# A change to a kernel

A Trainium2 kernel in raw Bass. Each change is traced through the code before it is run; then its result is given, and at the end why.

## The kernel

This version passes the check below. Parts that the changes do not touch are left out, as marked.

~~~python
import concourse.bass as bass
from concourse import mybir
from contextlib import ExitStack
F32 = mybir.dt.float32
F32R = mybir.dt.float32r
I32 = mybir.dt.int32
ALU = mybir.AluOpType
ACT = mybir.ActivationFunctionType
AX = mybir.AxisListType
P = 128
B, S, D = 8, 512, 512
KT = D // P
TT = S // P
H, DH = 16, 64
HP = H // 2
FF = 2048
NS, E = 16, 16
# ... lines 18 to 21 left out
def plain(ap):
    return ap.bitcast(F32)
# ... lines 24 to 26 left out
class Memory:
    def __init__(self, nc, stage, whole, taken=None):
        self.nc, self.stage, self.whole, self.taken = nc, stage, whole, taken
    def sbuf(self, name, shape, dtype=F32):
        return self.stage.enter_context(self.nc.sbuf_tensor(name, shape, dtype))
    def bank(self, name):
        return self.stage.enter_context(self.nc.psum_tensor(name, [P, 512], F32))
    def sem(self, name):
        if self.taken is None:
            return self.whole.enter_context(self.nc.semaphore(name))
        self.taken.append(self.nc.alloc_semaphore(name=name))
        return self.taken[-1]
# ... lines 39 to 55 left out
    for part, t in enumerate(place):
        for j in range(2):
            sp.dma_start(plain(t[:, 2 * j:2 * j + 2, :]), xnT_d[part, 2 * pair + j, :, k::2, tok]).then_inc(arrival, 16)
def keep_piece(sp, place, t_d, pair, i, stored):
    k, tok = i // TT, slice(i % TT * P, (i % TT + 1) * P)
    for part, t in enumerate(reversed(place)):
        sp.dma_start(t_d[pair, :, :, part, k, tok].rearrange("w p s -> p w s"), plain(t[:, :, :])).then_inc(stored, 16)
def sum_piece(nc, place):
    total, rest = (plain(t[:, :, :]) for t in place)
    b11, b21, b12, b22 = (plain(place[0][:, j, :]) for j in range(4))
# ... lines 66 to 70 left out
def factor_piece(nc, place):
    b11, b21, b12, b22 = (plain(place[0][:, j, :]) for j in range(4))
    nc.gpsimd.tensor_tensor(b22, b22, b11, ALU.subtract)
    nc.gpsimd.drain()
    nc.gpsimd.tensor_tensor(b21, b21, b22, ALU.subtract)
    nc.gpsimd.drain()
    nc.gpsimd.tensor_copy(place[1][:, :, :], plain(place[0][:, :, :]))
    nc.gpsimd.drain()
# ... lines 79 to 85 stand in the diff
        x_v = I["x"].rearrange("b (t p) d -> b p t d", p=P)
        x1_v = x1_d.rearrange("b (t p) d -> b p t d", p=P)
# ... lines 88 to 152 left out
        wo_in = [mem.sem(f"wo_in{k}") for k in range(2)]
        x1_out = whole.enter_context(nc.semaphore("x1_out"))
        xres_in, xnT_out = mem.sem("xres_in"), mem.sem("xnT_out")
# ... lines 156 to 162 left out
        scores, hi_probs, probs, low_probs, heads_out, inv_ready, heads_taken, o_done, out_ready, x_added = (
# ... lines 164 to 183 left out
        with nc.Block() as block:
            @block.sync
            def _(sp):
# ... lines 187 to 229 left out
                for b in range(B):
# ... lines 231 to 234 left out
                    for n in pieces_of(b):
# ... lines 236 to 239 left out
                        sp.wait_ge(xnT_out, 64 * (n // 8 + 1))
                        load_piece(sp, piece_place, xnT_d, n // 8, n % 8, piece_in)
                    if b + 2 < B:
                        following(b + 2)
                    if pieces_of(b):
# ... lines 245 to 251 stand in the diff
                sp.wait_ge(xnT_out, B * 32)
                sp.wait_ge(piece_out, PIECES * 32)
            @block.tensor
            def _(pe):
# ... lines 256 to 311 left out
                def maxima(b, i):
# ... lines 313 to 321 left out
                    for t in range(TT):
                        rows = slice(t * P, (t + 1) * P)
                        for odd in range(2):
                            half = halves[odd]
# ... lines 326 to 448 left out
            def _(act):
# ... lines 450 to 515 left out
                for b in range(B):
# ... lines 517 to 527 left out
                    if b + 2 < B:
                        for k in range(KT):
                            high_x(b + 2, k)
# ... lines 531 to 536 stand in the diff
                nc.gpsimd.drain()
                nc.gpsimd.affine_select(out=ident[:, :], in_=ident[:, :], compare_op=ALU.not_equal, fill=1.0,
# ... lines 539 to 590 left out
            def _(dve):
# ... lines 592 to 720 left out
                places = [(slice(0, DH), slice(0, DH)), (slice(DH, 3 * DH), slice(0, P))]
# ... lines 722 to 764 left out
                for b in range(B):
# ... lines 766 to 785 left out
                    if b + 2 < B:
# ... lines 787 to 791 left out
                            variances(range(ROWS))
# ... lines 793 to 798 stand in the diff
def several_blocks(nc, whole, taken, I, ident, gates, many, x1_d):
    with ExitStack() as stage:
        mem = Memory(nc, stage, whole, taken)
        x_v = I["x"].rearrange("b (t p) d -> b p t d", p=P)
        c_v = I["ctx_1024"].rearrange("b (t p) d -> b p t d", p=P)
        x1_v = x1_d.rearrange("b (t p) d -> b p t d", p=P)
# ... lines 805 to 825 left out
        weights_in, rows_in, x1_out = (mem.sem(f"all_{n}") for n in ("weights_in", "rows_in", "x1_out"))
# ... lines 827 to 835 left out
        half = [slice(0, DH), slice(DH, P)]
        with nc.Block() as block:
# ... lines 838 to 856 left out
            def _(pe):
                with pe.If(pe.value_load(many[0:1, 0:1], min_val=0, max_val=1) == 1):
                    pe.wait_ge(weights_in, 96)
                    with pe.Fori(0, B) as b:
                        D, A = b * DVE_N, b * ACT_N
# ... lines 862 to 902 left out
            def _(act):
                with act.If(act.value_load(many[0:1, 0:1], min_val=0, max_val=1) == 1):
                    act.wait_ge(weights_in, 96)
                    with act.Fori(0, B) as b:
                        D, T = b * DVE_N, b * PE_N
# ... lines 908 to 922 left out
            def _(dve):
                with dve.If(dve.value_load(many[0:1, 0:1], min_val=0, max_val=1) == 1):
                    nc.vector.memset(ones[:, :], 1.0)
                    dve.wait_ge(weights_in, 96)
                    with dve.Fori(0, B) as b:
# ... lines 928 to 947 left out
                        for n, (i, odd, t) in enumerate(turns):
# ... lines 949 to 961 left out
                            nc.vector.tensor_copy(acc[half[odd], i, t * P:(t + 1) * P], bank[2][half[odd], 0:P]).then_inc(dve_step, 1)
                        after(dve, pe_step, T + PE_N)
                        for t in range(TT):
                            last = nc.vector.scalar_tensor_tensor(x_rows[:, t, :], bank[4 + t][:, :], gates[:, 0:1], x_rows[:, t, :], ALU.mult, ALU.add)
                        last.then_inc(dve_step, 1)
FFQ = 16
PRODUCTS = ("a11_b11", "a12_b21", "s2_t2", "s1_t1", "s4_b22", "s3_t3", "a22_t4")
# ... lines 969 to 975 stand in the diff
        w2_v = I["L0_xattn_Wff2"].rearrange("(f p) n -> f p n", p=P)
        PAIRS = B // 2
        CHUNKS = FFQ // 2
        HK = KT // 2 * P
        TILES = 2 * TT
        PIECES = 2 * TT
# ... lines 982 to 999 stand in the diff
        raw2 = [mem.sbuf(f"ff_raw_w2_{i}", [P, D]) for i in range(2)]
        UP = [mem.bank(f"ff_up{i}") for i in range(6)]
# ... lines 1002 to 1015 stand in the diff
        bank_read = [p1_kept, a0_made, u2_made, gate1_made, a1_made, u3_made, gate0_made]
# ... lines 1017 to 1023 stand in the diff
        use = lambda n, i: 7 * (n - PLAIN) + i
        up_bank = lambda n, i: UP[use(n, i) % len(UP)]
        chunk_over = lambda g: (g + 1) * TILES
        raw_of = lambda f: raw_ring[f % 2] if f else first_raw
        flat = lambda t: t.rearrange("p k s -> p (k s)")
        piece_no = lambda pair, i: pair * PIECES + i - made_pieces
        last_group, last_chunk = PAIRS * FFQ, PAIRS * CHUNKS
        def group_over(engine, n):
            engine.wait_ge(product[S3_T3 if n < PLAIN else A22_T4], n + 1)
        def sync(sp, slot):
            def load_raw(f):
                for g in range(2):
                    sp.dma_start(raw_ring[f % 2][:, g, :].rearrange("p (k n) -> p k n", k=KT), wff1_block(I, f)[g]).then_inc(raw_in[f % 2], 16)
# ... lines 1037 to 1041 left out
            def load_factor(i, pair):
                b0, b1 = 2 * pair, 2 * pair + 1
                if i == A11_B11:
                    load_quarter(factor[i], b0, 0, factor_in[i])
                elif i == A12_B21:
                    load_quarter(factor[i], b0, 1, factor_in[i])
                elif i == S4_B22:
                    load_quarter(factor[i], b1, 1, factor_in[i])
                else:
                    which = (S1_T1, A22_T4, S3_T3, S2_T2).index(i)
                    sp.dma_start(plain(factor[i][:, :, :, :]), t_d[pair, which]).then_inc(factor_in[i], 16)
# ... lines 1053 to 1056 left out
                sp.dma_start(x_v[2 * pair + i], xs[i][:, :, :]).then_inc(x_out[i], 16)
            def keep_w1(f):
                sp.wait_ge(w1_lo, step_of[f])
                if f < PLAIN:
                    sp.wait_ge(first_lo, 3 * (f + 1))
                sp.dma_start(w1_d[f], plain(w1[ring(f)][:, :, :, :])).then_inc(w1_kept[ring(f)], 16)
            def keep_w2(f):
                sp.wait_ge(w2_lo, f + 1)
                sp.dma_start(w2_d[f], plain(w2[f % 4][:, :, :])).then_inc(w2_kept[f % 4], 16)
            def load_w1_factors(n):
                f = n % FFQ
                group_over(sp, n - 3)
                if n < 2 * FFQ:
                    sp.wait_ge(w1_kept[ring(f)], 16 * (f // 3 + 1))
                if n - 3 < FFQ:
                    sp.wait_ge(w1_kept[ring(n)], 16 * ((n - 3) // 3 + 1))
                sp.dma_start(plain(w1[ring(n)][:, :, :, :]), w1_d[f]).then_inc(w1_in[ring(n)], 16)
            def load_w2_parts(n):
                f = n % FFQ
                sp.wait_ge(down_ready, chunk_over((n - 4) // 2))
                if n < 2 * FFQ:
                    sp.wait_ge(w2_kept[f % 4], 16 * (f // 4 + 1))
                if n - 4 < FFQ:
                    sp.wait_ge(w2_kept[f % 4], 16 * ((n - 4) // 4 + 1))
                sp.dma_start(plain(w2[f % 4][:, :, :]), w2_d[f]).then_inc(w2_in[f % 4], 16)
# ... lines 1082 to 1090 left out
            def turn_over(pair):
# ... lines 1092 to 1094 left out
                for i in range(7):
                    sp.wait_ge(product[i], n + FFQ if i in (A12_B21, S4_B22, S3_T3, A22_T4) else seven(n + FFQ - 1))
# ... lines 1097 to 1104 left out
                    load_w2_parts(n + FFQ + j)
                for i in range(2):
# ... lines 1107 to 1114 stand in the diff
            load_raw(2)
            load_raw2(0)
            load_raw2(1)
            for i in (S2_T2, S1_T1, S3_T3, A22_T4):
                load_factor(i, 0)
            sp.wait_ge(w1_lo, step_of[2])
# ... lines 1121 to 1129 left out
            sp.wait_ge(w1_lo, step_of[1])
# ... lines 1131 to 1146 left out
            for pair in range(1, PAIRS):
                if pair == PAIRS - 1:
                    load_slot(sp, "rows")
                for f in range(FFQ - 3):
# ... lines 1151 to 1153 left out
                            load_w2_parts(pair * FFQ + f + 2 + j)
                    if pair + 1 < PAIRS:
# ... lines 1156 to 1167 stand in the diff
        def tensor(pe, slot):
            def multiply(bank, w, x, start, stop):
                c = 0
                for k in range(2):
                    for a, m in products([w[:, part, k * P:(k + 1) * P] for part in range(2)], [x[:, part, k, :] for part in range(2)]):
                        last = nc.tensor.matmul(bank[:, :], a, m, start=start and c == 0, stop=stop and c == 5)
                        c += 1
                return last
            def arrived(i, pair):
                pe.wait_ge(factor_in[i], 16 * (pair + 1))
            def plain_group(n):
                X, Y, Z = UP[3 * n:3 * n + 3]
                W = w1[ring(n)]
                A = [[W[:, :, 0, :], W[:, :, 1, :]], [a21[:, n, :, :], W[:, :, 6, :]]]
                pe.wait_ge(first_lo, 3 * (n + 1))
                for j, (b, arrival) in enumerate(((factor[A11_B11], factor_in[A11_B11]), (factor[A12_B21], factor_in[A12_B21]))):
                    pe.wait_ge(arrival, 16)
                    one = multiply(Y, A[0][j], b, j == 0, j == 1)
                    two = multiply(X, A[1][j], b, j == 0, j == 1)
                one.then_inc(product[A12_B21], 1)
                two.then_inc(product[A22_T4], 1)
                for j, (b, arrival) in enumerate(((b12, b12_in), (factor[S4_B22], factor_in[S4_B22]))):
                    pe.wait_ge(arrival, 16)
                    one = multiply(Z, A[0][j], b, j == 0, j == 1)
                    two = multiply(DN[n % 2], A[1][j], b, j == 0, j == 1)
                one.then_inc(product[S4_B22], 1)
                two.then_inc(product[S3_T3], 1)
            def group(n):
                pair = n // FFQ
                if pair:
                    pe.wait_ge(w1_in[ring(n)], 16 * ((n - FFQ) // 3 + 1))
                else:
                    pe.wait_ge(w1_lo, step_of[n])
                for i in range(7):
# ... lines 1202 to 1205 left out
                        pe.wait_ge(bank_read[j], before + 1)
                    elif i % 3 == 0:
                        pe.wait_ge(gate0_done, i // 3 + 1)
                    else:
                        pe.wait_ge(u_made, 2 * (i // 3) + 2)
                    multiply(up_bank(n, i), w1[ring(n)][:, :, i, :], factor[i], True, True).then_inc(product[i], 1)
            def down(g, tiles):
                n = 2 * g
                if tiles[0] == 0:
                    pe.wait_ge(u_lo, 2 * n + 4)
                    for j in range(2):
                        if n < FFQ:
                            pe.wait_ge(w2_lo, n + j + 1)
# ... lines 1219 to 1250 left out
            pe.wait_ge(u_made, 2 * last_group)
# ... lines 1252 to 1256 left out
            down(last_chunk - 1, range(2, 5))
            slot.turn_first_rows(pe)
# ... lines 1259 to 1265 stand in the diff
                raw, hi = raw_of(f), w1[ring(f)]
                nc.scalar.copy(hi[:, 0, 0:2, :].rearrange("p i n -> p (i n)"), raw[:, 0, :]).then_inc(a_hi, 1)
                nc.scalar.copy(hi[:, 0, 6, :], raw[:, 1, HK:]).then_inc(a_hi, 1)
                if f < PLAIN:
                    nc.scalar.copy(a21[:, f, 0, :], raw[:, 1, 0:HK]).then_inc(a_hi, 1)
            def high_s(f):
                act.wait_ge(s_made, step_of[f])
                nc.scalar.copy(w1[ring(f)][:, 0, 2:6, :].rearrange("p i n -> p (i n)"), s_sums[:, :]).then_inc(s_hi, 1)
            def high_w2(f):
                act.wait_ge(raw2_in[f % 2], 16 * (f // 2 + 1))
                if f == 3:
                    group_over(act, 1)
                if f >= 4:
                    act.wait_ge(down_ready, chunk_over((f - 4) // 2))
                    act.wait_ge(w2_kept[f % 4], 16 * (f // 4))
                nc.scalar.copy(w2[f % 4][:, 0, :], raw2[f % 2][:, :]).then_inc(w2_hi, 1)
            def silu1(n):
                if n < PLAIN:
                    act.wait_ge(product[S3_T3], n + 1)
# ... lines 1285 to 1288 left out
            def silu0(n):
                if n < PLAIN:
                    act.wait_ge(product[A22_T4], n + 1)
# ... lines 1292 to 1295 left out
            def high_u(n, i):
# ... lines 1297 to 1299 left out
                nc.scalar.copy(u[n % 4][:, i, 0, :], (first, second)[i][n % 2][:, :]).then_inc(u_hi, 1)
            def keep_p1(n):
                act.wait_ge(product[A11_B11], seven(n))
                act.wait_ge(u_made, 2 * (n - 2) + 2)
                nc.scalar.copy(gate0[n % 2][:, :], up_bank(n, A11_B11)[:, :]).then_inc(p1_kept, 1)
# ... lines 1305 to 1313 left out
            def finish(n):
                silu1(n)
# ... lines 1316 to 1322 stand in the diff
            high_w2(0)
# ... lines 1324 to 1361 left out
        def gpsimd(pool):
            tt = nc.gpsimd.tensor_tensor
            def sum_w1(f):
                raw = raw_of(f)
                a11, a12, a21_, a22 = raw[:, 0, 0:HK], raw[:, 0, HK:], raw[:, 1, 0:HK], raw[:, 1, HK:]
                s2, s1, s4, s3 = (s_sums[:, i * HK:(i + 1) * HK] for i in range(4))
                pool.wait_ge(*((raw_in[f % 2], 32 * ((f + 1) // 2)) if f else (first_raw_in, 32)))
# ... lines 1369 to 1371 left out
                tt(s2, s1, a11, ALU.subtract)
                nc.gpsimd.drain()
                tt(s4, a12, s2, ALU.subtract).then_inc(s_made, 1)
            def low_w1(f):
                raw, (hi, lo) = raw_of(f), [w1[ring(f)][:, part] for part in range(2)]
                flat = lambda t: t.rearrange("p i n -> p (i n)")
                if f >= PLAIN:
                    pool.wait_ge(a_hi, a_hi_count(f))
                    tt(flat(lo[:, 0:2, :]), raw[:, 0, :], flat(plain(hi[:, 0:2, :])), ALU.subtract)
                    tt(lo[:, 6, :], raw[:, 1, HK:], plain(hi[:, 6, :]), ALU.subtract)
                nc.gpsimd.drain()
                pool.wait_ge(s_hi, step_of[f])
                tt(flat(lo[:, 2:6, :]), s_sums[:, :], flat(plain(hi[:, 2:6, :])), ALU.subtract).then_inc(w1_lo, 1)
                nc.gpsimd.drain()
            def make_w2(f):
                pool.wait_ge(w2_hi, f + 1)
                tt(w2[f % 4][:, 1, :], raw2[f % 2][:, :], plain(w2[f % 4][:, 0, :]), ALU.subtract).then_inc(w2_lo, 1)
# ... lines 1389 to 1402 left out
            for f in range(3, FFQ):
# ... lines 1404 to 1407 left out
                if 0 <= f - 4 < PIECES and piece_no(1, f - 4) >= 0:
                    make_piece(1, f - 4)
            make_w2(FFQ - 1)
            for pair in range(2, PAIRS):
                for i in range(PIECES):
                    make_piece(pair, i)
        def vector(dve, slot):
            v = nc.vector
            def first_lows(f):
                raw, lo = raw_of(f), w1[ring(f)]
                dve.wait_ge(a_hi, a_hi_count(f))
                v.tensor_tensor(lo[:, 1, 0:2, :].rearrange("p i n -> p (i n)"), raw[:, 0, :], plain(lo[:, 0, 0:2, :]).rearrange("p i n -> p (i n)"), ALU.subtract).then_inc(first_lo, 1)
                v.tensor_tensor(lo[:, 1, 6, :], raw[:, 1, HK:], plain(lo[:, 0, 6, :]), ALU.subtract).then_inc(first_lo, 1)
                v.tensor_tensor(a21[:, f, 1, :], raw[:, 1, 0:HK], plain(a21[:, f, 0, :]), ALU.subtract).then_inc(first_lo, 1)
            def make_gate0(n):
                dve.wait_ge(product[A22_T4], n + 1)
                place = gate0[n % 2][:, :]
                v.tensor_tensor(place, up_bank(n, A22_T4)[:, :], place, ALU.add).then_inc(gate0_made, 1)
            def make_u(n, i):
                dve.wait_ge((gate0_done, gate1_done)[i], n + 1)
                place, s = (first, second)[i][n % 2][:, :], (gate0, gate1)[i][n % 2][:, :]
                v.tensor_tensor(place, s, UP[3 * n + 1 + i][:, :] if n < PLAIN else place, ALU.mult).then_inc(u_made, 1)
            def low_u(n, i):
                dve.wait_ge(u_hi, 2 * n + 2 - i)
                v.tensor_tensor(u[n % 4][:, i, 1, :], (first, second)[i][n % 2][:, :], plain(u[n % 4][:, i, 0, :]), ALU.subtract).then_inc(u_lo, 1)
            def make_a0(n):
                dve.wait_ge(product[A12_B21], n + 1)
# ... lines 1435 to 1465 left out
            def residual(g, tiles):
                pair = g // CHUNKS
                for t in tiles:
# ... lines 1469 to 1472 left out
                    place = xs[i][:, t % TT, :]
                    v.scalar_tensor_tensor(place, DN[m % 2][:, :], gates[:, 0:1], place, ALU.mult, ALU.add).then_inc(down_taken, 1)
# ... lines 1475 to 1483 left out
            def see_rows(b):
                v.drain()
# ... lines 1486 to 1492 stand in the diff
            finish(2, 0)
# ... lines 1494 to 1528 left out
            v.drain()
# ... lines 1530 to 1536 stand in the diff
    vectors = {f"{n}_col": sbuf(f"d_b{n}_col", [P, KT]) for n in "kq"}
    vectors["sq"] = sbuf("sq", [NS, D])
    return w, xin, vectors
def load_slot_vectors(sp, I, vectors, small_in):
    sp.dma_start(vectors["sq"][:, :], I["L0_ffn_slot_query"].rearrange("o s d -> (o s) d")).then_inc(small_in, 16)
    for n in "kq":
        sp.dma_start(vectors[f"{n}_col"][:, :], I[f"L0_ffn_d_b{n}"].rearrange("(k p) -> p k", p=P), allow_slow_non_contiguous=True).then_inc(small_in, 16)
class SlotSteps:
    def __init__(self, second_rows, turn_weights, make_queries, make_products, turn_first_rows, first_copies, first_statistics, keep_queries, keep_products, keep_first_rows):
        self.second_rows = second_rows
        self.turn_weights, self.make_queries, self.make_products, self.turn_first_rows = turn_weights, make_queries, make_products, turn_first_rows
        self.first_copies, self.first_statistics = first_copies, first_statistics
        self.keep_queries, self.keep_products, self.keep_first_rows = keep_queries, keep_products, keep_first_rows
def slot_attention(nc, whole, I, ident, x_stats, slot_w, weights_in, wo_in, xin, x_in, vectors, small_in, ff, x1_stored, ff_down, low_bytes, o2T, hT, x1_d, yT_d):
    with ExitStack() as stage:
        mem = Memory(nc, stage, whole)
        x_v = x1_d.rearrange("b (t p) d -> b p t d", p=P)
# ... lines 1554 to 1559 stand in the diff
            bo_rows = over.sbuf("bo_rows", [P, D])
        mem.sbuf("slot_weights_place", [P, 4, KT, D])
        every = mem.sbuf("every", [NS, P])
        mean, var, rstd, half = (mem.sbuf(f"y_{n}", [P, B * TT]) for n in ("mean", "var", "rstd", "half"))
# ... lines 1564 to 1570 left out
        with nc.sbuf_tensor("e_w1_0", [P, KT, FF], F32) as first_w1:
# ... lines 1572 to 1576 left out
        with nc.sbuf_tensor("e_wg_0", [P, KT, FF], F32) as first_wg:
            pass
        yn = [mem.sbuf(f"yn_{part}", [P, 2, TT, D], F32R) for part in ("hi", "lo")]
        with nc.sbuf_tensor("e_w2_0", [P, FF // P, D], F32) as first_w2:
# ... lines 1581 to 1586 left out
        with nc.sbuf_tensor("e_w2_1", [P, FF // P, D], F32) as second_w2:
# ... lines 1588 to 1598 left out
        w1_in, wg_in, w2_in = ([mem.sem(f"e_{n}_in{i}") for i in range(2)] for n in ("w1", "wg", "w2"))
# ... lines 1600 to 1627 left out
        def load_rows(sp, b):
            sp.dma_start(xin[:, :, :], x_v[b]).then_inc(x_in, 16)
# ... lines 1630 to 1678 left out
        def turn_rows(pe, b):
            pe.wait_ge(y_ready, b + 1)
            for k in range(KT):
                bank = claim(pe, "y", b, k)
                for t in range(TT):
                    last = nc.tensor.transpose(bank[:, t * P:(t + 1) * P], y[:, t, k * P:(k + 1) * P], ident[:, :])
                last.then_inc(g_ready, 1)
        def turn_weights(pe):
            pe.wait_ge(small_in, 48)
# ... lines 1688 to 1694 stand in the diff
                last.then_inc(built, 1)
        def make_queries(pe):
# ... lines 1697 to 1719 left out
        def tensor(pe):
# ... lines 1721 to 1772 left out
            turn_sums(B - 2)
            for i in range(2):
# ... lines 1775 to 1780 stand in the diff
                        h = c * CH + g
                        last = nc.tensor.matmul(G[0][g * SD:(g + 1) * SD, c * P:(c + 1) * P], wv[:, k, h * SD:(h + 1) * SD],
# ... lines 1783 to 1789 stand in the diff
            pe.wait_ge(gains_in, (3 * B + 3) * 16)
            pe.wait_ge(kept, KEPT["o1"])
            for k in range(KT):
                nc.tensor.matmul(G[1][:, k * P:(k + 1) * P], o1[:, k * P:(k + 1) * P], ident[:, :], start=True, stop=False)
# ... lines 1794 to 1858 left out
        def statistics(first, last):
            part = slice(first, last)
# ... lines 1861 to 2013 left out
def experts(nc, whole, I, ident, hT, o2T, early_w, w1_in, wg_in, w2_in):
    with ExitStack() as stage:
        mem = Memory(nc, stage, whole)
# ... lines 2017 to 2028 left out
        w1_0, wg_0, w2_0, w2_1 = early_w
        mem.sbuf("e_filler", [P, 224 // 4])
        with nc.sbuf_tensor("c_wqT", [P, KT, D], F32) as wqT:
            pass
        w1_1 = mem.sbuf("e_w1_1", [P, KT, FF])
        with nc.sbuf_tensor("c_lent", [P, 4, KT, D], F32) as lent:
            pass
        mem.sbuf("w1_0_place", [P, KT, FF])
        with nc.sbuf_tensor("c_wo", [P, KT, D], F32) as c_wo:
# ... lines 2038 to 2042 left out
        w1, wg, w2 = [w1_0, w1_1], [wg_0, wg_1], [w2_0, w2_1]
        bias_rows = [wg[1][0:E, i, :] for i in range(2)]
        UP = [mem.bank(f"e_{n}") for n in "ug"]
# ... lines 2046 to 2248 left out
def token_attention(nc, whole, I, ident, gates, low_bytes, early_weights, o2T, bo_place, x1_d, yT_d, out):
    lent, wo, wqT, bias, wk_in, wv_in, wo_in, c_small_in = early_weights
    wk, wv = (lent[:, i, :, :] for i in (1, 2))
    with ExitStack() as stage:
        mem = Memory(nc, stage, whole)
        HT = HS // P
# ... lines 2255 to 2257 left out
        PB = TT // 2
# ... lines 2259 to 2266 left out
        with nc.sbuf_tensor("c_last_pT", [P, 2, PB, 2, HT, P], F32R) as last_pT:
# ... lines 2268 to 2272 left out
        with nc.sbuf_tensor("c_lent_place", [P, 3, KT, D], F32):
            with nc.sbuf_tensor("v_pairs", [P, KT, B, 2, NS], F32) as v_pairs:
# ... lines 2275 to 2324 left out
        with nc.Block() as block:
# ... lines 2326 to 2518 left out
            def _(pool):
# ... lines 2520 to 2524 left out
                for b in range(B):
# ... lines 2526 to 2528 left out
                    hi, lo = vw_place(b, 1)
                    nc.gpsimd.tensor_tensor(lo, raw[:, b % TT, :], plain(hi), ALU.subtract).then_inc(w_lo_pool, 1)
            @block.vector
            def _(dve):
# ... lines 2533 to 2553 left out
                def low_parts(b):
                    for j in range(PB):
                        dve.wait_ge(p_hi, b * PB + j + 1)
                        flat = [p[:, j].rearrange("p t r n -> p (t r n)") for p in values_of(b)]
                        nc.vector.tensor_tensor(flat[1], turned_bank(b, j)[:, :], plain(flat[0]), ALU.subtract).then_inc(p_lo, 1)
# ... lines 2559 to 2563 left out
                def keys_low(k, g):
                    hi, lo = wk_place(k, g)
                    dve.wait_ge(w_hi, hi_done["wk", k, g])
                    nc.vector.tensor_tensor(lo, of_heads(of_bank("wk", k, g)), plain(hi), ALU.subtract).then_inc(w_free, 1)
                def values_low(b):
                    hi, lo = vw_place(b, 0)
# ... lines 2570 to 2614 left out
def gated_block(nc, I, out):
    scratch = lambda name, shape: nc.dram_tensor(name, shape, F32, kind="Internal").ap()
    x1_d = scratch("x1", [B, S, D])
    xnT_d = scratch("xnT", [2, B, P, KT, S])
    t_d = scratch("ff_t_factors", [B // 2, 4, P, 2, 2, S])
    made_pieces = 12
    with ExitStack() as whole:
# ... lines 2622 to 2637 stand in the diff
        with nc.sbuf_tensor("bo_place", [P, D], F32R) as bo_place:
            pass
        o2T = sbuf(whole, "o2T", [P, KT, P])
        with ExitStack() as until_experts:
            hT = sbuf(until_experts, "hT", [P, KT, E, B])
            with ExitStack() as until_slots:
                x_stats = sbuf(until_slots, "x_stats", [P, B * TT, 6])
                slot_w_in, slot_wo_in, slot_x_in, slot_small_in = (whole.enter_context(nc.semaphore(f"slot_{n}_in")) for n in ("weights", "wo", "x", "small"))
                with ExitStack() as place:
                    slot_w, slot_x, slot_vectors = slot_places(nc, place, expert_low_bytes())
                def load_slot(sp, what):
                    if what == "rows":
                        load_slot_vectors(sp, I, slot_vectors, slot_small_in)
# ... lines 2651 to 2658 stand in the diff
        token_attention(nc, whole, I, ident, gates, 4 * KT * E * B + expert_low_bytes(), early_weights, o2T, bo_place, x1_d, xnT_d, out)
INPUTS = ["x", "ctx_1024", "mask_BxS2_ik0", "g_xattn", "g_ffn"] + [f"L0_xattn_{n}" for n in (
    "gamma", "ctx_gamma", "Wq", "Wkv", "Wout", "Wff1", "Wff2")] + ["L0_ffn_slot_query"] + [
    f"L0_ffn_{a}_{w}{n}" for a in "dc" for w in "Wb" for n in "qkvo"] + [
# ... lines 2663 to 2668 left out
    arrays, I = {}, {}
# ... lines 2670 to 2672 left out
        I[name] = nc.dram_tensor(f"in_{name}", a.shape, mybir.dt.from_np(a.dtype), kind="ExternalInput").ap()
# ... lines 2674 to 2676 left out
~~~

## The check

Each version is built for the chip and then run in the instruction-level simulator with its race detector on. The run must end, and the outputs must be finite and agree with the reference within bounds. A version can fail by a data race, a semaphore race, a deadlock, NaN or inf, wrong values, a read of memory that it has not written, or a refusal by the build. The simulator fills memory that was never written with NaN and refuses most reads of bytes that still belong to an earlier tile.

## Change 1, to the kernel above

~~~diff
--- before.py
+++ after.py
@@ -79,7 +79,7 @@
 def split_piece(nc, place, made):
     nc.gpsimd.tensor_tensor(place[0][:, :, :], plain(place[0][:, :, :]), plain(place[1][:, :, :]), ALU.subtract).then_inc(made, 1)
     nc.gpsimd.drain()
-def cross_attention(nc, whole, taken, I, ident, gates, many, load_wff1, x1_d, xnT_d, t_d, PIECES):
+def cross_attention(nc, whole, taken, I, ident, gates, many, first, x1_d, xnT_d, t_d, PIECES):
     with ExitStack() as stage:
         mem = Memory(nc, stage, whole, taken)
         pair_bank = lambda name: stage.enter_context(nc.psum_tensor(name, [P, 2, 512], F32))
@@ -245,7 +245,9 @@
                         keep(pieces_of(b)[1])
                     if b == late:
                         sp.wait_ge(g_ready, len(order))
-                        load_wff1(sp)
+                        first.load_weights(sp)
+                        sp.wait_ge(xnT_out, B * 32)
+                        first.load_rows(sp)
                     for t in range(TT):
                         sp.wait_ge(x_added, b * TT + t + 1)
                         sp.dma_start(x1_v[b][:, t, :], x_rows[:, t, :]).then_inc(x1_out, 16)
@@ -531,6 +533,8 @@
                         high_context(b + 2)
                     if b + 3 < B:
                         deviations(b + 6)
+                act.wait_ge(heads_out, B * HP)
+                first.high_parts(act)
             @block.gpsimd
             def _(pool):
                 nc.gpsimd.memset(ident[:, :], 0.0)
@@ -793,6 +797,8 @@
                         keys_values(b + 2)
                     if b + 1 < B:
                         maxima_by_head(b + 1)
+                    if b + 1 == B:
+                        first.low_parts(dve)
                     if b != late:
                         add_rows(b, range(TT))
         return x1_out, B * (TT * 16)
@@ -969,7 +975,32 @@
 A11_B11, A12_B21, S2_T2, S1_T1, S4_B22, S3_T3, A22_T4 = range(7)
 def wff1_block(I, f):
     return I["L0_xattn_Wff1"].rearrange("(k p) (g f n) -> f g p k n", p=P, g=2, f=FFQ)[f]
-def feed_forward(nc, whole, I, gates, first_raw, first_raw_in, turned_place, x_stats, load_slot, x1_begun, x1_d, xnT_d, t_d, made_pieces):
+class FirstGroup:
+    def __init__(self, nc, whole, plan, I, xnT_d):
+        self.nc, self.I, self.xnT_d = nc, I, xnT_d
+        self.raw, self.w1, (self.b11, self.b21), self.a21 = plan
+        self.raw_in, self.a_hi, self.first_lo, *self.factor_in = (whole.enter_context(nc.semaphore(f"ff_first_{n}")) for n in ("raw_in", "a_hi", "a_lo", "b11_in", "b21_in"))
+    def load_weights(self, sp):
+        for g in range(2):
+            sp.dma_start(self.raw[:, g, :].rearrange("p (k n) -> p k n", k=KT), wff1_block(self.I, 0)[g]).then_inc(self.raw_in, 16)
+    def load_rows(self, sp):
+        for half, place in enumerate((self.b11, self.b21)):
+            sp.dma_start(plain(place[:, :, :, :]).rearrange("p t k s -> p t (k s)"),
+                         self.xnT_d[:, 0, :, 2 * half:2 * half + 2, :].rearrange("t p k s -> p t (k s)")).then_inc(self.factor_in[half], 16)
+    def places(self):
+        HK = KT // 2 * P
+        raw = [self.raw[:, 0, :], self.raw[:, 1, HK:], self.raw[:, 1, 0:HK]]
+        parts = [[self.w1[:, part, 0:2, :].rearrange("p i n -> p (i n)"), self.w1[:, part, 6, :], self.a21[:, 0, part, :]] for part in range(2)]
+        return list(zip(raw, *parts))
+    def high_parts(self, act):
+        act.wait_ge(self.raw_in, 32)
+        for raw, hi, lo in self.places():
+            self.nc.scalar.copy(hi, raw).then_inc(self.a_hi, 1)
+    def low_parts(self, dve):
+        for n, (raw, hi, lo) in enumerate(self.places()):
+            dve.wait_ge(self.a_hi, n + 1)
+            self.nc.vector.tensor_tensor(lo, raw, plain(hi), ALU.subtract).then_inc(self.first_lo, 1)
+def feed_forward(nc, whole, I, gates, early, turned_place, x_stats, load_slot, x1_begun, x1_d, xnT_d, t_d, made_pieces):
     with ExitStack() as stage:
         mem = Memory(nc, stage, whole)
         x_v = x1_d.rearrange("b (t p) d -> b p t d", p=P)
@@ -982,18 +1013,17 @@
         scratch = lambda name, shape: nc.dram_tensor(name, shape, F32, kind="Internal").ap()
         w1_d = scratch("ff_w1_factors", [FFQ, P, 2, 7, HK])
         w2_d = scratch("ff_w2_parts", [FFQ, P, 2, D])
-        w1 = [mem.sbuf(f"w1_{i}", [P, 2, 7, HK], F32R) for i in range(3)]
+        w1 = [mem.sbuf(f"w1_{i}", [P, 2, 7, HK], F32R) for i in (0, 2, 1)]
+        w1 = [w1[0], w1[2], w1[1]]
         slots = {}
-        for name in ("b11", "b21", "t1", "b12", "t2", "b22", "t3", "t4"):
+        for name in ("b22", "t2", "t1", "b12", "b11", "b21", "t3", "t4"):
             slots[name] = mem.sbuf(f"ff_{name}", [P, 2, 2, S], F32R)
         factor = [slots[n] for n in ("b11", "b21", "t2", "t1", "b22", "t3", "t4")]
         b12 = slots["b12"]
         first, second, gate0, gate1 = ([mem.sbuf(f"ff_{n}{i}", [P, S]) for i in range(2)] for n in ("first", "second", "gate0", "gate1"))
         u = [mem.sbuf(f"u{i}", [P, 2, 2, S], F32R) for i in range(4)]
-        w2 = [mem.sbuf(f"w2_{i}", [P, 2, D], F32R) for i in range(3)]
-        with nc.sbuf_tensor("ff_a21", [P, 2, 2, HK], F32R) as a21:
-            pass
-        w2.append(mem.sbuf("w2_3", [P, 2, D], F32R))
+        w2 = [mem.sbuf(f"w2_{i}", [P, 2, D], F32R) for i in range(4)]
+        a21, first_raw, first_raw_in, a_hi, first_lo = early.a21, early.raw, early.raw_in, early.a_hi, early.first_lo
         xs = [mem.sbuf(f"ff_x{i}", [P, TT, D]) for i in range(2)]
         raw_ring = [mem.sbuf(f"ff_raw{i}", [P, 2, KT * P]) for i in range(2)]
         s_sums = mem.sbuf("ff_s_sums", [P, 4 * HK])
@@ -1002,14 +1032,14 @@
         DN = [mem.bank(f"ff_down{i}") for i in range(2)]
         raw_in = [mem.sem(f"ff_raw_in{i}") for i in range(2)]
         raw2_in = [mem.sem(f"ff_raw2_in{i}") for i in range(2)]
-        factor_in = [mem.sem(f"ff_factor_in{i}") for i in range(7)]
+        factor_in = early.factor_in + [mem.sem(f"ff_factor_in{i}") for i in range(2, 7)]
         b12_in = mem.sem("ff_b12_in")
         w1_in, w1_kept = ([mem.sem(f"ff_w1_{n}{i}") for i in range(3)] for n in ("in", "kept"))
         w2_in, w2_kept = ([mem.sem(f"ff_w2_{n}{i}") for i in range(4)] for n in ("in", "kept"))
         x_in, x_out = ([mem.sem(f"ff_x_{n}{i}") for i in range(2)] for n in ("in", "out"))
         t_in, t_made, t_out = (mem.sem(f"ff_t_{n}") for n in ("in", "made", "out"))
         product = [mem.sem(f"ff_{n}") for n in PRODUCTS]
-        a_hi, first_lo, s_made, s_hi, w1_lo, w2_hi, w2_lo = (mem.sem(f"ff_{n}") for n in ("a_hi", "first_lo", "s_made", "s_hi", "w1_lo", "w2_hi", "w2_lo"))
+        s_made, s_hi, w1_lo, w2_hi, w2_lo = (mem.sem(f"ff_{n}") for n in ("s_made", "s_hi", "w1_lo", "w2_hi", "w2_lo"))
         p1_kept, gate0_done, gate1_done, u_hi = (mem.sem(f"ff_{n}") for n in ("p1_kept", "gate0_done", "gate1_done", "u_hi"))
         a0_made, u2_made, a1_made, u3_made, gate0_made, gate1_made, u_made, u_lo = (
             mem.sem(f"ff_{n}") for n in ("a0_made", "u2_made", "a1_made", "u3_made", "gate0_made", "gate1_made", "u_made", "u_lo"))
@@ -1017,7 +1047,7 @@
         down_ready, down_taken, rows_seen = (mem.sem(f"ff_{n}") for n in ("down_ready", "down_taken", "rows_seen"))
         PLAIN = 2
         seven = lambda n: n + 1 - PLAIN
-        ring = lambda n: (n + 2) % 3
+        ring = lambda n: n % 3
         made_order = [2, 0, 1, *range(3, FFQ)]
         step_of = {f: j + 1 for j, f in enumerate(made_order)}
         a_hi_count = lambda f: 2 * (f + 1) + min(f + 1, PLAIN)
@@ -1107,8 +1137,6 @@
                     sp.wait_ge(x_out[i], 16 * (pair + 1))
                     sp.wait_ge(rows_seen, 2 * pair + i + 1)
                     load_x(pair + 1, i)
-            load_factor(A11_B11, 0)
-            load_factor(A12_B21, 0)
             load_raw(1)
             load_quarter(b12, 1, 0, b12_in)
             load_factor(S4_B22, 0)
@@ -1156,12 +1184,10 @@
                         pieces(pair + 1, f)
                 if pair + 1 < PAIRS:
                     turn_over(pair)
-            group_over(sp, last_group - 3)
-            load_slot(sp, "q")
             group_over(sp, last_group - 2)
-            load_slot(sp, "kv")
+            load_slot(sp, "kq")
             group_over(sp, last_group - 1)
-            load_slot(sp, "o")
+            load_slot(sp, "vo")
             slot.second_rows(sp)
             for i in range(2):
                 store_x(PAIRS - 1, i)
@@ -1259,7 +1285,7 @@
             down(last_chunk - 1, range(5, TILES))
         def scalar(act, slot):
             def high_a(f):
-                act.wait_ge(*((raw_in[f % 2], 32 * ((f + 1) // 2)) if f else (first_raw_in, 32)))
+                act.wait_ge(raw_in[f % 2], 32 * ((f + 1) // 2))
                 if f >= 3:
                     group_over(act, f - 3)
                     act.wait_ge(w1_kept[ring(f)], 16 * (f // 3))
@@ -1316,7 +1342,6 @@
                 silu0(n)
                 high_u(n, 1)
                 high_u(n, 0)
-            high_a(0)
             high_a(1)
             high_a(2)
             high_s(2)
@@ -1486,7 +1511,6 @@
                 for t in range(TT):
                     last = v.bn_stats(x_stats[:, b * TT + t, :], xs[b % 2][:, t, :])
                 last.then_inc(rows_seen, 1)
-            first_lows(0)
             first_lows(1)
             group(1, True)
             group(2, True)
@@ -1530,7 +1554,7 @@
         return (sync, tensor, scalar, gpsimd, vector), (x_out, PAIRS * 16), (down_ready, down_taken, last_chunk * TILES)
 def slot_places(nc, stack, low_bytes):
     sbuf = lambda name, shape: stack.enter_context(nc.sbuf_tensor(name, shape, F32))
-    w = {n: sbuf(f"d_w{n}", [P, KT, D]) for n in "qkvo"}
+    w = {n: sbuf(f"d_w{n}", [P, KT, D]) for n in "ovkq"}
     sbuf("to_slot_rows", [P, (low_bytes - 4 * (B * TT * 6 + 4 * KT * D)) // 4 + 2 * KT * HS + 2 * KT * D])
     xin = sbuf("y_xin", [P, TT, D])
     sbuf("to_slot_vectors", [P, 3 * KT * FF + 18 * 256 + 576])
@@ -1554,6 +1578,7 @@
         CH = P // SD
         with ExitStack() as after_prelude:
             over = Memory(nc, after_prelude, whole)
+            over.sbuf("values_out_weights_place", [P, 2, KT, D])
             e_gain, e_shift, h_in, o1 = (over.sbuf(n, [P, D]) for n in ("e_gain", "e_shift", "h_in", "o1"))
             oT = over.sbuf("oT_s", [P, KT, P])
             b2 = over.sbuf("e_b2_rows", [E, D])
@@ -1688,7 +1713,7 @@
             for k in range(KT):
                 last = nc.tensor.transpose(G[4][:, k * NS:(k + 1) * NS], sq[:, k * P:(k + 1) * P], ident[0:NS, 0:NS])
             last.then_inc(built, 1)
-            pe.wait_ge(weights_in, 48)
+            pe.wait_ge(weights_in, 32)
             for c in range(KT):
                 for k in range(KT):
                     last = nc.tensor.transpose(G[c][:, k * P:(k + 1) * P], wk[:, k, c * P:(c + 1) * P], ident[:, :])
@@ -1775,6 +1800,7 @@
                 sums(B - 1, i)
             turn_sums(B - 1)
             pe.wait_ge(g_free, len(order))
+            pe.wait_ge(wo_in, 32)
             for c in range(KT):
                 for k in range(KT):
                     for g in range(CH):
@@ -1783,7 +1809,6 @@
                                                 zT[:, k, h, :, :].rearrange("p b s -> p (b s)"), start=k == 0, stop=k == KT - 1)
             last.then_inc(built, 1)
             pe.wait_ge(kept, KEPT["oT"])
-            pe.wait_ge(wo_in, 16)
             for k in range(KT):
                 last = nc.tensor.matmul(G[2][:, :], oT[:, k, :], wo[:, k, :], start=k == 0, stop=k == KT - 1)
             last.then_inc(built, 1)
@@ -2622,16 +2647,21 @@
         sbuf = lambda stack, name, shape: stack.enter_context(nc.sbuf_tensor(name, shape, F32))
         ident, gates = sbuf(whole, "ident", [P, P]), sbuf(whole, "gates", [P, 2])
         many = whole.enter_context(nc.sbuf_tensor("many", [1, 1], I32))
+        reserved = lambda plan, name, shape: plan.enter_context(nc.sbuf_tensor(name, shape, F32R))
+        HK = KT // 2 * P
         with ExitStack() as plan:
             first_raw = sbuf(plan, "ff_first_raw", [P, 2, KT * P])
+            sbuf(plan, "ff_first_stats_place", [P, B * TT * 6])
+            first_w1 = reserved(plan, "ff_first_w1", [P, 2, 7, HK])
+            sbuf(plan, "ff_first_other_places", [P, 2 * 2 * 7 * HK + 4 * KT * S])
+            first_b = [reserved(plan, f"ff_first_b{n}", [P, 2, 2, S]) for n in ("11", "21")]
+            sbuf(plan, "ff_first_sums_place", [P, 2 * KT * S + 8 * S + 3 * KT * S])
+            first_a21 = reserved(plan, "ff_first_a21", [P, 2, 2, HK])
         with ExitStack() as plan:
             turned_place = [plan.enter_context(nc.sbuf_tensor(f"ff_t_{n}", [P, 4, P], F32R)) for n in ("sum", "high")]
-        first_raw_in = whole.enter_context(nc.semaphore("ff_first_raw_in"))
-        def load_wff1(sp):
-            for g in range(2):
-                sp.dma_start(first_raw[:, g, :].rearrange("p (k n) -> p k n", k=KT), wff1_block(I, 0)[g]).then_inc(first_raw_in, 16)
+        first = FirstGroup(nc, whole, (first_raw, first_w1, first_b, first_a21), I, xnT_d)
         taken = []
-        x1_begun = cross_attention(nc, whole, taken, I, ident, gates, many, load_wff1, x1_d, xnT_d, t_d, made_pieces)
+        x1_begun = cross_attention(nc, whole, taken, I, ident, gates, many, first, x1_d, xnT_d, t_d, made_pieces)
         several_blocks(nc, whole, taken, I, ident, gates, many, x1_d)
         nc.clear_and_free_semaphores(taken)
         nc.all_engine_barrier()
@@ -2651,8 +2681,8 @@
                         sp.dma_start(slot_x[:, :, :], x1_d.rearrange("b (t p) d -> b p t d", p=P)[0]).then_inc(slot_x_in, 16)
                     else:
                         for w in what:
-                            sp.dma_start(slot_w[w][:, :, :], I[f"L0_ffn_d_W{w}"].rearrange("(k p) n -> p k n", p=P)).then_inc(slot_wo_in if w == "o" else slot_w_in, 16)
-                ff, x1_stored, ff_down = feed_forward(nc, whole, I, gates, first_raw, first_raw_in, turned_place, x_stats, load_slot, x1_begun, x1_d, xnT_d, t_d, made_pieces)
+                            sp.dma_start(slot_w[w][:, :, :], I[f"L0_ffn_d_W{w}"].rearrange("(k p) n -> p k n", p=P)).then_inc(slot_wo_in if w in "vo" else slot_w_in, 16)
+                ff, x1_stored, ff_down = feed_forward(nc, whole, I, gates, first, turned_place, x_stats, load_slot, x1_begun, x1_d, xnT_d, t_d, made_pieces)
                 early_w, w1_in, wg_in, w2_in = slot_attention(nc, whole, I, ident, x_stats, slot_w, slot_w_in, slot_wo_in, slot_x, slot_x_in, slot_vectors, slot_small_in,
                                                               ff, x1_stored, ff_down, expert_low_bytes(), o2T, hT, x1_d, xnT_d)
             early_weights = experts(nc, whole, I, ident, hT, o2T, early_w, w1_in, wg_in, w2_in)
~~~

### Trace

1. Hunks, in order.
- cross_attention: parameter `load_wff1` becomes `first`.
- sp at `b == late`: `load_weights`, a wait `xnT_out >= B*32`, then `load_rows`.
- ACT tail: wait `heads_out`, then `high_parts`. DVE at `b + 1 == B`: `low_parts`.
- FirstGroup: 5 semaphores, 4 DMAs, 3 copies, 3 subtracts.
- feed_forward buffers: w1 addresses 0,2,1; slot order b22,t2,t1,b12,b11,b21,t3,t4; a21 leaves the w2_3 place.
- Semaphores `factor_in[0:2]`, `a_hi`, `first_lo` come from `early`; `ring = n % 3`.
- sp drops two `load_factor`; slot loads become "kq" then "vo". ACT drops `high_a(0)`, DVE `first_lows(0)`.
- slot_places order "ovkq"; a filler of [P,2,KT,D]; `weights_in` 48 to 32; `wo_in` 16 to 32, moved earlier.
- gated_block: the plan of early places.

2. Do the planned places match feed_forward's? Bytes per partition after `many`: plan raw 2*512*4 = 4096, against o2T 2048 + hT 4*16*8*4 = 2048. The stats place of 768 equals x_stats. `first_w1` at 4864 has 2*7*256*4 = 14336, and w1_0 starts at 4864 too. The filler is 28672 + 32768: two more w1 buffers and four slots of 8192 (b22, t2, t1, b12). So b11 is at 80640 and b21 at 88832 in both. a21 starts at 97024 + 16384 (t3, t4) + 16384 (eight [P,S]) + 24576 = 154368, which is after u0, u1, u2 and therefore on u3, 4096 of its 8192 bytes.

3. w1 indexing. The list comprehension yields [w1_0, w1_2, w1_1]; `[w1[0], w1[2], w1[1]]` gives indices 0,1,2 at addresses first, third, second. `ring(0) = 0` is the first address, where FirstGroup wrote. Counts such as `16 * (f // 3 + 1)` on `w1_kept[ring(f)]` depend only on residues: f=0,3,6 share one semaphore and reach 16,32,48. For f=16, `w1_in[1]` gets 16 and `(16-16)//3+1 = 1`. The relabelling is consistent.

4. First-group counts. `load_weights` adds 2*16 = 32 to raw_in; `high_parts` waits 32. It adds 3 to a_hi; `a_hi_count(0) = 2+1 = 3`, `a_hi_count(1) = 6`. `low_parts` waits 1,2,3 and adds 3 to first_lo; `plain_group(0)` waits 3 and group 1 waits 6. `keep_w1(0)` waits `first_lo` 3. `sum_w1(0)` still waits `first_raw_in` 32. In `high_a` the remaining calls have f >= 1: f=1 waits raw_in[1] >= 32, f=2 waits raw_in[0] >= 32.

5. b11 and b21. `load_rows` reads `xnT_d[:, 0, :, 0:2, :]` and `2:4`. `load_piece` puts `k::2` into b11/b21 (k, then k+2), so halves 0:2 and 2:4 agree with that. Each DMA adds 16; PE waits 16, and pair 1 waits 32 after one further load by `load_factor`. Two DRAM writes feed it; the wait `xnT_out >= B*32` is the same total that sp already waits for at the end of the block, so all stores have landed.

6. Can that wait hang sp? At `late` all of `g_ready` has arrived. The xnT stores' issuing lines are not printed; `following(b + 2)` ends at b = B-3, and no printed line after `late` issues an xnT store. Nothing shown makes a cycle. DVE's `low_parts` waits a_hi, which waits raw_in, which waits `g_ready` at `len(order)`. Along that chain, a cycle would need `order` to contain something made by DVE's last `add_rows`; outputs have their own `out_ready`, and the `order` line is omitted. This remains a risk, without evidence.

7. Do early writes hit live cross-attention buffers? b11/b21 are gated by all of `g_ready`, w1 and a21 by `heads_out >= B*HP`. The cross-attention allocations are left out, so the overlap cannot be computed. DVE inherits ACT's gate through a_hi. The choice of a late address for b11/b21 fits such gates, but proves nothing.

8. several_blocks runs between. It writes only when `many` is 1; its allocations are omitted. The waiting raw block already had to survive it, and now a larger area must. The drawn inputs' value of `many` is not printed.

9. Names: PE reads `ff_b11` and `w1_0`, written as `ff_first_b11` and `ff_first_w1`. The bytes are the same by step 2 and are written before the barrier or waited for, so they are not NaN. Would a record of ownership object? The old code already uses `first_raw` after its plan closed and another name was laid there, so allocation lifetime alone does not trigger a refusal; writing by one name and reading by another is new, however. This is the least certain point.

10. a21 on u3. The last reader is `plain_group(1)`. u[3] is first written by `high_u(3, i)`, whose source `first`/`second` for n=3 is made by `make_u` after gate work on group 3. PE matmuls complete in program order (the Trainium skill's TensorE page), and group 3's product increments come after group 1. That closes it, given that the omitted wait lines of `high_u` cover its own source. w2_3 now has no tenant before it.

11. Slot weights, relative to w1's base: o 0-8192, v 8192-16384, k 16384-24576, q 24576-32768. w1_0 is 0-14336, w1_2 14336-28672, w1_1 28672-43008. Groups 61, 62, 63 use rings 1, 2, 0. After group 62, "kq" (16384-32768) touches w1_2 and w1_1, both finished. After group 63, "vo" covers w1_0 and the end of w1_2. Safe.

12. Slot waits. k and q give 32; v and o give 32 on `wo_in`. The first printed `wv` read follows the new `wo_in` 32; `wo` follows later on the same queue, so dropping wait 16 loses nothing. Partial counts do not matter since the full sum is awaited.

13. Filler: 16384 + 4*2048 + oT 2048 + b2 2048 + bo_rows 2048 = 30720, under 32768. e_gain now sits on k; oT, b2 and bo_rows on q. If b2's or bo_rows' load waits only for k's transposes, it would race `make_queries`; those loads are not printed, so nothing is established.

14. Operand rules: ACT copy into F32R and DVE subtract of SBUF operands have the forms that the old `high_a` and `first_lows` used. Shapes are 512, 256, 256 on each side. Semaphores: four more are live during cross attention; the later total is unchanged.

15. Weighing. Addresses, counts, ring and slot loads agree exactly. The riskiest new access is PE's read of w1_0 and b11 filled in the previous stage, closed by the byte sums of step 2 and `pe.wait_ge(first_lo, 3 * (n + 1))` and `pe.wait_ge(arrival, 16)`. What remains is a race with unseen cross buffers or over q, or an objection to names. A pass is the forecast.

Verdict before the run: it passes the check (chance of passing: 70 in 100).

### Result

The version read memory that it had not written, or went out of bounds.

~~~text
RuntimeError: Attempt to read data for sbuf tensor w1_0 (id: 104) accessed memory that's potentially conflicting with
  - ff_first_w1 (line 2650, 
~~~

## Trying a fix

Step 9 names this: `w1_0` (id 104) is read over bytes written as `ff_first_w1`, whose helper `reserved` is line 2650; the message is cut there. The repair can use the writer's handles for `w1[0]`, and for `b11` and `b21`, keeping the new allocations as places.

~~~diff
--- before.py
+++ after.py
@@ -1015,8 +1015,9 @@
         w2_d = scratch("ff_w2_parts", [FFQ, P, 2, D])
         w1 = [mem.sbuf(f"w1_{i}", [P, 2, 7, HK], F32R) for i in (0, 2, 1)]
-        w1 = [w1[0], w1[2], w1[1]]
+        w1 = [early.w1, w1[2], w1[1]]
         slots = {}
         for name in ("b22", "t2", "t1", "b12", "b11", "b21", "t3", "t4"):
             slots[name] = mem.sbuf(f"ff_{name}", [P, 2, 2, S], F32R)
+        slots.update(b11=early.b11, b21=early.b21)
         factor = [slots[n] for n in ("b11", "b21", "t2", "t1", "b22", "t3", "t4")]
         b12 = slots["b12"]
~~~

Writes and reads of the first w1 place, b11 and b21 now go through one handle each, as `first_raw` and `a21` already do after their plan closes. Addresses, shapes, space and semaphore counts stay as they were; step 2's sums give 4864, 80640 and 88832 for both. A fault hidden behind this one could remain, such as a race with unprinted cross-attention buffers or a slot load over q, so some doubt is left. Chance of passing: 84 in 100.

The patched version passed the check.

The pass confirms the ownership fault at `w1_0`. That `b11` and `b21` needed the same mend follows from the code; no run tested that line alone. The patch quiets the check: engines, addresses, waits and order stay as in the change, and it gives up none of it. The patched version was not run on a chip. The printed lines show no other place to mend.

## Why change 1 failed

The rule comes from the check's statement that most reads of bytes still belonging to an earlier tile are refused: here it refuses them even at an equal address and after a correct wait. Before the change `high_a(0)`, `first_lows(0)` and the readers all took `w1[ring(f)]`, and `load_factor` wrote the same `factor[i]` that PE read. By these lines a chip would read the intended bytes, so only the checker objects (not run).

The trace in hindsight. Step 9 stopped short. It saw "writing by one name and reading by another" and then left it open, after the argument that `first_raw` was already used after its plan closed. That precedent lacks the new feature: `first_raw` was handed into `feed_forward` as the same object, so its writer and readers shared a tensor. In the changed code `early.raw` and `early.a21` are handed over likewise, but w1, b11 and b21 are not. Step 5 also closed b11 and b21 on layout, counts and the store wait, all of which hold, without asking under which tensor they are read.

Setting `self.w1` beside `W = w1[ring(n)]` decides the case before the run. Step 15 then listed names as a leftover and called equal bytes a closure.

Step 11 has a slip: v covers 8192 to 16384, so "vo" reaches the start of w1_2 (14336 to 28672), not its end. Its conclusion stands, since group 62 is over by then.

To carry over. When a change fills a later stage's buffer early through a reserved tensor, check for each operand that the reader uses the very tensor that was written; for most reads, equal addresses and correct semaphores do not satisfy this simulator.
